# A change to a kernel

A Trainium2 kernel in raw Bass. Each change is traced through the code before it is run; then its result is given, and at the end why.

## The inputs

From the reference program:

~~~python
kernel_name = 'mk_seq_preln_d1_jaxref_r8_09df77'
_drawn_inputs = setup_inputs
def setup_inputs(seed: int=0):
    np.random.seed(seed)
    _w = jnp.asarray
    def _L0_attn_setup():
        import jax, jax.numpy as jnp
        import numpy as np
        HIDDEN = 512
        HEADS = 32
        D_K = HIDDEN // HEADS
        key = jax.random.key(seed)
        ks = jax.random.split(key, 5)
        scale = 1.0 / np.sqrt(HIDDEN)
        x = jax.random.normal(ks[0], (2, 256, HIDDEN), dtype=jnp.float32)
        w_q = jax.random.uniform(ks[1], (HIDDEN, HIDDEN), jnp.float32, -scale, scale)
        w_k = jax.random.uniform(ks[2], (HIDDEN, HIDDEN), jnp.float32, -scale, scale)
        w_v = jax.random.uniform(ks[3], (HIDDEN, HIDDEN), jnp.float32, -scale, scale)
        w_o = jax.random.uniform(ks[4], (HIDDEN, HIDDEN), jnp.float32, -scale, scale)
        return {'x': x, 'w_q': w_q, 'w_k': w_k, 'w_v': w_v, 'w_o': w_o}
    _L0_attn_in = _L0_attn_setup()
    def _L0_ffn_setup():
        import jax, jax.numpy as jnp
        import numpy as np
        import math
        SQRT7 = math.sqrt(7.0)
        EPS = 1e-05
        def int4_quant(x):
            beta = jnp.mean(jnp.abs(x), axis=-1, keepdims=True)
            x_q = jnp.clip(jnp.round(x * SQRT7 / (beta + EPS)), -8, 7)
            return x_q * (beta * SQRT7) / SQRT7
        def int8_quant(x):
            gamma = jnp.max(jnp.abs(x), axis=-1, keepdims=True)
            x_q = jnp.clip(jnp.round(x * 127.0 / (gamma + EPS)), -128, 127)
            return x_q * gamma / 127.0
        def bitlinear(x, w, scale):
            w_mean = jnp.mean(jnp.abs(w))
            w_q = jnp.clip(jnp.round(w / (w_mean + EPS)), -1.0, 1.0)
            w_eff = w_q * w_mean * scale
            return jnp.einsum('...i,oi->...o', x, w_eff)
        key = jax.random.key(seed)
        ks = jax.random.split(key, 4)
        H, I = (512, 1376)
        B, S = (2, 256)
        x = jax.random.normal(ks[0], (B, S, H), dtype=jnp.float32)
        w_gate = jax.random.uniform(ks[1], (I, H), jnp.float32, -1.0, 1.0) / np.sqrt(H)
        w_up = jax.random.uniform(ks[2], (I, H), jnp.float32, -1.0, 1.0) / np.sqrt(H)
        w_down = jax.random.uniform(ks[3], (H, I), jnp.float32, -1.0, 1.0) / np.sqrt(I)
        ones = jnp.ones((1,), jnp.float32)
        return {'x': x, 'w_gate': w_gate, 'w_up': w_up, 'w_down': w_down, 's_gate': ones, 's_up': ones, 's_down': ones}
    _L0_ffn_in = _L0_ffn_setup()
    _d = {'L0_attn_x': _L0_attn_in['x'], 'L0_attn_w_q': _L0_attn_in['w_q'], 'L0_attn_w_k': _L0_attn_in['w_k'], 'L0_attn_w_v': _L0_attn_in['w_v'], 'L0_attn_w_o': _L0_attn_in['w_o'], 'L0_ffn_w_gate': _L0_ffn_in['w_gate'], 'L0_ffn_w_up': _L0_ffn_in['w_up'], 'L0_ffn_w_down': _L0_ffn_in['w_down'], 'L0_ffn_s_gate': _L0_ffn_in['s_gate'], 'L0_ffn_s_up': _L0_ffn_in['s_up'], 'L0_ffn_s_down': _L0_ffn_in['s_down']}
    _x0 = _d['L0_attn_x']
    _d['L0_attn_x'] = jax.random.normal(jax.random.fold_in(jax.random.key(seed), 1), (2, 1024, 512), dtype=_x0.dtype)
    del _x0
    return _d
def setup_inputs(seed=0):
    import zlib
    import numpy as np
    out = dict(_drawn_inputs(seed))
    spreads = {}
    factors = {}
    for name, (base, spread) in spreads.items():
        noise = np.random.default_rng([zlib.crc32(name.encode()), seed]).standard_normal(out[name].shape)
        drawn = base * np.exp(spread * noise) if base else spread * noise
        out[name] = jnp.asarray(drawn.astype(out[name].dtype))
    for name, factor in factors.items():
        out[name] = (out[name] * factor).astype(out[name].dtype)
    return out
~~~

## The kernel

This version passes the check below. Parts that the changes do not touch are left out, as marked.

~~~python
from contextlib import ExitStack
import numpy as np
import concourse.bass as bass
from concourse import mybir
ALU = mybir.AluOpType
ACT = mybir.ActivationFunctionType
AX = mybir.AxisListType
F32 = mybir.dt.float32
BF16 = mybir.dt.bfloat16
FP16 = mybir.dt.float16
I32 = mybir.dt.int32
I16 = mybir.dt.int16
P = 128
BATCH, SEQ, HID = 2, 1024, 512
HEADS, DK = 32, 16
INTER = 1376
LN_EPS = 1e-5
Q_EPS = 1e-5
SQRT7 = float(np.sqrt(7.0))
MAGIC = 12582912.0
INT_BIAS = 16384.0
MAGIC16 = MAGIC + INT_BIAS
TOK = BATCH * SEQ
TILES = TOK // P
BT = SEQ // P
KT = HID // P
SH = P // DK
SUPERS = BATCH * HEADS // SH
SPB = HEADS // SH
GH = 4
HALF = 512
KEYT = SEQ // P
STEPS = 4 * KEYT
EARLY_TRANSPOSES = {4: 8, 5: 10, 6: 12, 7: 14}
AHEAD = 16
SIDE = 64
PAIRS = SH // 2
ROWS = 3 * DK
AUG = ROWS + 2
AUX_HIGH, AUX_LOW = 32768.0, 8.0
HALF_RANGE = 32768.0
EXPONENT = 0x7F800000
IT = (INTER + P - 1) // P
ILAST = INTER - (IT - 1) * P
MEAN_BANK = (7, 6, 7)
WEIGHT_LOADS = (13, 18, 23)
WEIGHT_SUMS = (14, 19, 24)
WEIGHT_MEANS = (16, 21, 26)
WEIGHT_ROUNDS = (17, 22, 27)
JOBS = 4 * SUPERS
UNITS = 4 * SUPERS
UNIT_ITEMS = 32
SUP_ITEMS = 4 * UNIT_ITEMS
JOBS_AHEAD = 6
S_BANKS, T_BANK, T_BANKS, AV_BANK = 3, 3, 3, 6
X_SCALE = 1024.0
W_SCALE = 16.0
CHAIN = (1, 0, 2)
NORM_BANK = (7, 6, 3)
CHUNKS = ((0, 512), (512, 512), (1024, INTER - 1024))
NCH = len(CHUNKS)
WCOL = KT * INTER
DCOL = IT * HID
XRING = 8
TAIL = 16
def build(nc, x, wqT, wkT, wvT, woT, wgT, wuT, wdT, s_gate, s_up, s_down, out):
    ctx = ExitStack()
    with ctx:
        def sb(name, shape, dt):
            return ctx.enter_context(nc.sbuf_tensor(name, shape, dt))
        def sem(name):
            return ctx.enter_context(nc.semaphore(name))
        parts_d = nc.dram_tensor("parts_d", [SUPERS, 2, SH, 2, DK, SEQ], FP16, kind="Internal").ap()
        att_d = nc.dram_tensor("att_d", [BATCH, 2 * DK, SH, SPB, SEQ], F32, kind="Internal").ap()
        rden_d = nc.dram_tensor("rden_d", [BATCH, SH, SPB, SEQ], F32, kind="Internal").ap()
        XV = sb("XV", [P, 4, 4096], F32)
        QK = sb("QK", [P, 2, PAIRS, 2, SEQ], FP16)
        PB = sb("PB", [P, 3, GH, HALF], F32)
# ... lines 79 to 83 left out
        OS = sb("OS", [P, 2, HALF], F32)
# ... lines 85 to 101 left out
        sqsum = sb("sqsum", [P, 3], F32)
        sqtot = sb("sqtot", [P, 3], F32)
        rnorm = sb("rnorm", [P, 3], F32)
        qkscale = sb("qkscale", [P, 3], F32)
        wscale = sb("wscale", [P, 3], F32)
        vback = sb("vback", [P, 2], F32)
        expscale = sb("expscale", [P, 3], F32)
        wsum = sb("wsum", [P, 3, 4], F32)
        wtot = sb("wtot", [P, 3], F32)
        wmean = sb("wmean", [P, 3], F32)
        wrec = sb("wrec", [P, 3], F32)
        wfac = sb("wfac", [P, 3], F32)
        gu = sb("gu", [P, 3], F32)
        srow = sb("srow", [1, 3], F32)
        scal = sb("scal", [P, 3], F32)
        wfd = sb("wfd", [P, 1], F32)
        magic = sb("magic", [P, 1], F32)
        magic16 = sb("magic16", [P, 1], F32)
        bsum = sb("bsum", [P, 4], F32)
        bq = sb("bq", [P, 2, 3], F32)
        agu = sb("agu", [P, 2, 3], F32)
        hmx = sb("hmx", [P, 2, 4], F32)
        hm = sb("hm", [P, 2, 4], F32)
        fbag = sb("fbag", [P, TILES, 2], F32)
        frstd = sb("frstd", [P, TILES], F32)
        def xin(t):
            if t < 4:
                return PB[:, 0, t]
            if t < BT:
                return XV[:, 3, (t - 4) * HID:(t - 3) * HID]
            return XV[:, 2, (t - BT) * HID:(t - BT + 1) * HID]
        xnr = PB[:, 1]
        tern = [tg[:, :, :].rearrange("p k n -> p (k n)"), tu[:, :, :].rearrange("p k n -> p (k n)"),
                td[:, :, :].rearrange("p k n -> p (k n)")]
        QUARTERS = (INTER, INTER, DCOL // 4)
        DQ = DCOL // 4
        def raw(w, q):
            n = QUARTERS[w]
            return XV[:, (0, 3)[q // 2], q % 2 * n:(q % 2 + 1) * n]
        def ternq(w, q):
            n = (WCOL, WCOL, DCOL)[w] // 4
            return tern[w][:, q * n:(q + 1) * n]
# ... lines 144 to 157 left out
        xqT = vgb[:, 1024:2048].rearrange("p (s k t) -> p s k t", s=2, k=KT)
        qiT = PB[:, 2].rearrange("p h n -> p (h n)").bitcast(BF16)[:, 0:2 * IT * P].rearrange(
            "p (s k t) -> p s k t", s=2, k=IT)
        wraw = [t[:, :, :].rearrange("p k n -> p (k n)").bitcast(F32)[:, 0:KT * HID].rearrange("p (k n) -> p k n", k=KT)
                for t in (td, tu)] + [wo[:, :, :]]
        wv = PB[:, 2].rearrange("p h n -> p (h n)").bitcast(FP16).rearrange("p (a k n) -> p a k n", a=2, k=KT)
        wpart = [wqk[:, 0], wqk[:, 1], wv]
        xparts = [XV[:, b, :].bitcast(FP16).rearrange("p (a k t) -> p a k t", a=2, k=KT) for b in range(BATCH)]
        crow = OS[0:1, :, :].bitcast(FP16).rearrange("p r n -> p (r n)").rearrange("p (r n) -> p r n", r=2)
        ps = ctx.enter_context(nc.psum_tensor("ps", [P, 8, 512], F32))
        x_in = [sem(f"x_in{r}") for r in range(TILES)]
        s_in, wo_in = sem("s_in"), sem("wo_in")
        raw_in = [[sem(f"raw_in{w}_{h}") for h in range(2)] for w in range(3)]
        consts, ident_ok, id_zero = sem("consts"), sem("ident_ok"), sem("id_zero")
        bn_step, stats, var_ok, rs_ready = sem("bn_step"), sem("stats"), sem("var_ok"), sem("rs_ready")
        xn_ready, xt_psum, xt_copy = sem("xn_ready"), sem("xt_psum"), sem("xt_copy")
        v_psum, v_copy = sem("v_psum"), sem("v_copy")
        w_abs, w_tot, w_psum, w_fac, w_step = sem("w_abs"), sem("w_tot"), sem("w_psum"), sem("w_fac"), sem("w_step")
        w_round, w_min, w_tern = ([sem(f"{name}{w}") for w in range(3)] for name in ("w_round", "w_min", "w_tern"))
        s_psum3 = sem("s_psum3")
        job_psum, job_copy, job_split, spl_step = sem("job_psum"), sem("job_copy"), sem("job_split"), sem("spl_step")
        parts_out = [sem(f"parts_out{r}") for r in range(2)]
        k_stack, q_stack = sem("k_stack"), [sem(f"q_stack{h}") for h in range(2)]
        aux_set, aux_in = sem("aux_set"), sem("aux_in")
        wn_in, wn_sum, wn_psum, wn_tot = [sem(f"wn_in{w}") for w in range(3)], sem("wn_sum"), sem("wn_psum"), sem("wn_tot")
        wn_pow, wn_step, wn_scale, es_ready = sem("wn_pow"), sem("wn_step"), sem("wn_scale"), sem("es_ready")
        w_high, w_low, xl_ready, v_back = sem("w_high"), sem("w_low"), sem("xl_ready"), sem("v_back")
        vg_ready, vg_ones = sem("vg_ready"), sem("vg_ones")
        s_psum, s_used = sem("s_psum"), sem("s_used")
        nm_ready, nm_step, nm_parts = sem("nm_ready"), sem("nm_step"), sem("nm_parts")
        rows_psum, rows_used = sem("rows_psum"), sem("rows_used")
        nm_in = [sem(f"nm_in{r}") for r in range(2)]
        st_psum, probs, av_done = sem("st_psum"), sem("probs"), sem("av_done")
        os_copy, os_out = sem("os_copy"), [sem(f"os_out{r}") for r in range(2)]
        den_in = [sem(f"den_in{b}") for b in range(2)]
        num_in = [sem(f"num_in{b}") for b in range(2)]
        rdn_in = [sem(f"rdn_in{b}") for b in range(2)]
# ... lines 195 to 200 left out
        h_ready, hm_step, hs_ready, y_ready = sem("h_ready"), sem("hm_step"), sem("hs_ready"), sem("y_ready")
        hmx_ready, hw_ready, agu_ready, gu_step, magic_set = (sem("hmx_ready"), sem("hw_ready"), sem("agu_ready"),
                                                              sem("gu_step"), sem("magic_set"))
        qt_psum, qt_copy, d_psum, o_ready = sem("qt_psum"), sem("qt_copy"), sem("d_psum"), sem("o_ready")
        out_done = [sem(f"out_done{r}") for r in range(4)]
        scal_ok, down_zero, waits_carried = sem("scal_ok"), sem("down_zero"), sem("waits_carried")
        block = ctx.enter_context(nc.Block())
        def own_wait(eng, semaphore, value):
            eng.wait_ge(semaphore, value)
            eng.sem_inc(waits_carried, 1)
        def first(n, limit):
            return isinstance(n, int) and n < limit
        def step_items(step):
            found = []
            for j in range(4):
                n = (step + AHEAD) * 4 + j
                found.append((n // SUP_ITEMS, n % SUP_ITEMS // UNIT_ITEMS, n % UNIT_ITEMS))
            return found
        def item_at(sup, unit, k):
            return sup * SUP_ITEMS + unit * UNIT_ITEMS + k
        def item_of(k):
            return k // 8, k // 4 % 2, 1 - k % 2, k // 2 % 2
        def av_bank(unit):
            return AV_BANK + unit % 2
        def job_of(n):
            return n // 4, 1 - n % 4 // 2, n % 2
        def job_bank(n):
            return AV_BANK + (n + 1) % 2
        def job_pieces(unit, r):
            cuts = (0, 0, 0, 0, 3, 6, 8, 10, 12) if unit in WEIGHT_MEANS else (0, 0, 0, 2, 4, 6, 8, 10, 12)
            return range(cuts[r], cuts[r + 1])
        def job_in(unit):
            n = unit + JOBS_AHEAD
            return n if 0 <= unit and n < JOBS else None
        def tile_bank(t):
            return t % 4 if t < BT else 6 + t % 2
# ... lines 237 to 247 left out
        PRODUCTS = ((0, 0), (0, 1), (1, 0))
        def pe_tile_values(pe, t, k):
# ... lines 250 to 258 left out
            for m, (a, b) in enumerate(PRODUCTS):
                last = nc.tensor.matmul(ps[:, 4 + t % 2, :], xparts[t // BT][:, a, k, t % BT * P:(t % BT + 1) * P],
                                        wv[:, b, k, :], start=(k == 0 and m == 0), stop=(k == KT - 1 and m == 2))
            if k == KT - 1:
                last.then_inc(v_psum, 1)
        def pe_mean(pe, w):
            pe.wait_ge(w_tot, w + 1)
            pe.wait_ge(rows_used, WEIGHT_MEANS[w] + 2)
            nc.tensor.matmul(ps[:, MEAN_BANK[w], 8 * w:8 * w + 1], ones[:], wtot[:, w:w + 1], start=True, stop=True)\
                .then_inc(w_psum, 1)
        def pe_norm(pe, w):
            pe.wait_ge(wn_sum, CHAIN.index(w) + 1)
            nc.tensor.matmul(ps[:, NORM_BANK[w], w:w + 1], ones[:], sqsum[:, w:w + 1], start=True, stop=True)\
                .then_inc(wn_psum, 1)
# ... lines 273 to 343 left out
        def pe_av(pe, sup, step):
# ... lines 345 to 347 left out
            if kt == 0:
                if unit % 2 == 0:
                    pe.wait_ge(vg_ready, sup * 2 + (set_ + 1))
                if job_in(at - 1):
                    pe.wait_ge(job_copy, job_in(at - 1) + 1)
# ... lines 353 to 361 left out
            def item(step, j):
                ahead, unit, k = step_items(step)[j]
                if not (last and ahead):
                    pe_scores(pe, sup + ahead, unit, k)
# ... lines 366 to 390 left out
        def out_bank(t):
            return t % 2 if t < BT else 0
        def pe_attention_out(pe, t, groups=range(SPB)):
            for g in groups:
                if g == 0:
# ... lines 396 to 399 left out
                    elif t < BT:
                        pe.wait_ge(x2_ready, max(1, t - 1))
                    else:
                        pe.wait_ge(x2_ready, t)
# ... lines 404 to 407 left out
        def pe_xq_transpose(pe, t):
            pe.wait_ge(xq_ready, t + 1)
            if t >= 2:
                pe.wait_ge(qt_copy, (t - 1) * 2)
            dst = ps[:, 1, :].bitcast(BF16)
            for k in range(KT):
                last = nc.tensor.transpose(dst[:, k * P:(k + 1) * P], xh16[:, t % 2, k * P:(k + 1) * P], identb[:])
            last.then_inc(xq_psum, 1)
# ... lines 416 to 437 left out
        def pe_down(pe, t):
            pe.wait_ge(qt_copy, t * 2 + 2)
            if t >= 1:
                pe.wait_ge(o_ready, t)
            for k in range(IT):
                n = P if k < IT - 1 else ILAST
                last = nc.tensor.matmul(ps[:, 7, :], qiT[0:n, t % 2, k, :], td[0:n, k, :],
                                        start=(k == 0), stop=(k == IT - 1))
            last.then_inc(d_psum, 1)
        def tile_at(t):
            return 0 <= t < TILES
        @block.tensor
        def _(pe):
# ... lines 451 to 472 left out
            def items(n):
                for k in range(item, item + n):
                    pe_scores(pe, 0, k // UNIT_ITEMS, k % UNIT_ITEMS)
                return item + n
# ... lines 477 to 492 left out
            for w in range(3):
                pe.wait_ge(w_tern[w], 4)
            pe.wait_ge(w_fac, 3)
            pe_xq_transpose(pe, 0)
            for p in range(TILES + 1):
# ... lines 498 to 504 left out
                if tile_at(p + 1):
                    pe_xq_transpose(pe, p + 1)
                if p + 2 >= BT and tile_at(p + 2):
                    pe_attention_out(pe, p + 2)
                if tile_at(p - 1):
                    pe_down(pe, p - 1)
        def act_tile_copy(act, t):
            b = t // BT
            act.wait_ge(xt_psum, t + 1)
            nc.scalar.activation(xparts[b][:, 0, :, t % BT * P:(t % BT + 1) * P],
                                 ps[:, tile_bank(t), :].rearrange("p (k t) -> p k t", k=KT), ACT.Copy, scale=X_SCALE)\
                .then_inc(xt_copy, 1)
        def act_value_copy(act, t):
            act.wait_ge(v_psum, t + 1)
            if t == 0:
                act.wait_ge(v_back, 1)
            nc.scalar.activation(XV[:, 3 - t // BT, t % BT * HID:(t % BT + 1) * HID], ps[:, 4 + t % 2, :], ACT.Copy,
                                 scale=vback[:, 1:2])\
                .then_inc(v_copy, 1)
        def act_job(act, n):
            act.wait_ge(job_psum, n + 1)
            if n >= 2:
                act.wait_ge(job_split, n - 1)
            nc.scalar.activation(qk32[:, n % 2, :], ps[:, job_bank(n), :], ACT.Copy,
                                 scale=1.0 / (X_SCALE * W_SCALE)).then_inc(job_copy, 1)
        def act_squares(act, w):
            act.wait_ge(wn_in[w], 16)
            nc.scalar.activation(wpart[w][:, 0].bitcast(BF16), wraw[w], ACT.Square, accum_out=sqsum[:, w:w + 1])\
                .then_inc(wn_sum, 1)
        def act_weights(act, w, c, n):
            act.wait_ge(wn_scale, CHAIN.index(w) + 1)
            act.wait_ge(wn_sum, CHAIN.index(w) + 1)
            nc.scalar.activation(wpart[w][:, 0, :, c:c + n], wraw[w][:, :, c:c + n], ACT.Copy, scale=wscale[:, w:w + 1])\
                .then_inc(w_high, 1)
        def act_abs(act, w, q):
            act.wait_ge(raw_in[w][q // 2], 48 if (w, q // 2) == (2, 1) else 32)
            if w > 0 and q == 0:
                act.wait_ge(w_low, 5)
            if w == 2 and q == 3:
                act.wait_ge(down_zero, 1)
            nc.scalar.activation(ternq(w, q), raw(w, q), ACT.Abs, accum_out=wsum[:, w, q:q + 1]).then_inc(w_abs, 1)
        exp_reg = nc.scalar.alloc_register("exp_reg")
        def act_exp(act, sup, step, i):
            n = sup * 4 * STEPS + 4 * step + i
            at = sup * STEPS + step
            act.wait_ge(st_psum, n + 1)
            if i == 0 and at >= 3:
                act.wait_ge(av_done, at - 2)
            nc.scalar.activation(PB[:, at % 3, 2 * (i % 2) + i // 2, :], ps[:, T_BANK + n % T_BANKS, :],
                                 ACT.Exp, scale=exp_reg).then_inc(probs, 1)
        def act_sums(act, at):
            act.wait_ge(av_done, KEYT * (at + 1))
            act.wait_ge(os_out[at % 2], 16 * (at // 2 + 1))
            nc.scalar.activation(OS[:, at % 2, :], ps[:, av_bank(at), :], ACT.Copy).then_inc(os_copy, 1)
        def act_rows(act, at):
            act.wait_ge(rows_psum, at + 1)
            act.wait_ge(nm_in[at % 2], 32 * (at // 2 + 1))
            nc.scalar.activation(nmT[:, at % 2, :], ps[0:2 * GH, av_bank(at + (1 if at == 0 else 0)), :].bitcast(FP16)[:, 0:HALF],
                                 ACT.Copy).then_inc(rows_used, 1)
        def act_superunit(act, sup, last):
            for step in range(STEPS):
                at, r = sup * 4 + step // KEYT, step % KEYT
                if r == 2 and at + 1 < UNITS:
                    act_rows(act, at + 1)
                act_exp(act, sup, step, 0)
                act_exp(act, sup, step, 1)
                if r == 0 and job_in(at - 1):
                    act_job(act, job_in(at - 1))
                if r == 1 and at > 0:
                    act_sums(act, at - 1)
                act_exp(act, sup, step, 2)
                act_exp(act, sup, step, 3)
                if r in (3, 6):
                    for w in range(3):
                        if at - WEIGHT_SUMS[w] in (0, 1):
                            act_abs(act, w, 2 * (at - WEIGHT_SUMS[w]) + r // 6)
                if last and step in (22, 24):
                    act_abs_x(act, (step - 22) // 2)
            if last:
                act_sums(act, UNITS - 1)
        def act_abs_x(act, t):
            act.wait_ge(xh_ready, t + 1)
            if t >= 4:
                act.wait_ge(xq_ready, t - 3)
            if t >= 1:
                act.wait_ge(x_abs, t)
            nc.scalar.activation(junk, xh[:, t % 2, :], ACT.Abs, scale=1.0 / HID,
                                 accum_out=bsum[:, t % 4:t % 4 + 1]).then_inc(x_abs, 1)
        def act_xq_copy(act, t):
            act.wait_ge(xq_psum, t + 1)
            if t >= 2:
                act.wait_ge(u_psum, (t - 1) * NCH)
            nc.scalar.activation(xqT[:, t % 2].rearrange("p k t -> p (k t)"), ps[:, 1, :].bitcast(I16)[:, 0:HID],
                                 ACT.Copy, bias=-INT_BIAS).then_inc(xq_copy, 1)
        def act_gate(act, t, c):
            n, width = t * NCH + c, CHUNKS[c][1]
            act.wait_ge(g_psum, n + 1)
            if n >= 2:
                act.wait_ge(h_ready, n - 1)
            nc.scalar.activation(rel[:, n % 2, 0:width], ps[:, 2 + n % 2, 0:width], ACT.Relu,
                                 scale=agu[:, t % 2, 0:1]).then_inc(rel_ready, 1)
            act.wait_ge(rel_ready, n + 1)
            nc.scalar.activation(rel[:, n % 2, 0:width], rel[:, n % 2, 0:width], ACT.Square).then_inc(sq_ready, 1)
        def act_inner_round(act, t):
            act.wait_ge(hs_ready, t + 1)
            nc.scalar.activation(hin[:, t % 2, :], hin[:, t % 2, :], ACT.Identity, bias=magic16[:],
                                 scale=hm[:, t % 2, 2:3]).then_inc(y_ready, 1)
        def act_inner_copy(act, t):
# ... lines 613 to 616 left out
            nc.scalar.activation(qiT[:, t % 2, 8:10, :].rearrange("p k t -> p (k t)"), src[:, 4 * P:6 * P],
                                 ACT.Copy, bias=-INT_BIAS)
            nc.scalar.activation(qiT[0:ILAST, t % 2, 10, :], src[0:ILAST, 6 * P:7 * P],
                                 ACT.Copy, bias=-INT_BIAS).then_inc(qt_copy, 1)
            act.wait_ge(qt_psum, t * 2 + 2)
            nc.scalar.activation(qiT[:, t % 2, 0:8, :].rearrange("p k t -> p (k t)"), ps[:, 6, :].bitcast(I16),
                                 ACT.Copy, bias=-INT_BIAS).then_inc(qt_copy, 1)
        @block.scalar
        def _(act):
# ... lines 626 to 642 left out
            act_job(act, 3)
            act_weights(act, 1, 256, 256)
            act_job(act, 4)
            act_job(act, 5)
            act_weights(act, 0, 256, 256)
            for t in range(TILES):
                if t in EARLY_TRANSPOSES:
                    for n in range(2):
                        act_tile_copy(act, EARLY_TRANSPOSES[t] + n)
                act_value_copy(act, t)
                if t == 11:
                    act_rows(act, 0)
            act.wait_ge(es_ready, 1)
            act.reg_load(exp_reg, expscale[0:1, 2:3].bitcast(I32))
            for sup in range(SUPERS):
                act_superunit(act, sup, sup == SUPERS - 1)
            for w in range(3):
                act.wait_ge(w_tern[w], 4)
            act.wait_ge(magic_set, 1)
            act_xq_copy(act, 0)
            for p in range(TILES):
                act_gate(act, p, 0)
                act_gate(act, p, 1)
                if tile_at(p - 1):
                    act_inner_copy(act, p - 1)
                act_gate(act, p, 2)
                if tile_at(p + 1):
                    act_xq_copy(act, p + 1)
                act_inner_round(act, p)
                if tile_at(p + 2):
                    act_abs_x(act, p + 2)
            act_inner_copy(act, TILES - 1)
        def dve_bn(dve, t):
            dve.wait_ge(x_in[t], 16)
            if t >= 4:
                dve.wait_ge(stats, t // 4)
            nc.vector.bn_stats(bst[:, t % 4, :], xin(t)).then_inc(bn_step, 1)
        def dve_stats(dve, j):
            dve.wait_ge(bn_step, j * 4 + 4)
            if j > 0:
                dve.wait_ge(xn_ready, j * 4)
            for r in range(4):
                last = nc.vector.bn_aggr(bag[:, r, :], bst[:, r, :])
            last.then_inc(stats, 1)
        def dve_normalise(dve, t):
            if t % 4 == 0:
                dve.wait_ge(stats, t // 4 + 1)
                dve.wait_ge(rs_ready, t // 4 + 1)
            if t >= 4:
                dve.wait_ge(xt_psum, t - 3)
            nc.vector.tensor_scalar(xnr[:, t % 4, :], xin(t), bag[:, t % 4, 0:1], rstd[:, t % 4:t % 4 + 1],
                                    ALU.subtract, ALU.mult).then_inc(xn_ready, 1)
        def dve_tiles(dve, j):
            for r in range(4):
                dve_bn(dve, j * 4 + r)
            dve_stats(dve, j)
            for r in range(4):
                dve_normalise(dve, j * 4 + r)
        def dve_total(dve, w):
            dve.wait_ge(w_abs, 4 * w + 4)
            nc.vector.reduce_sum(wtot[:, w:w + 1], wsum[:, w, :], AX.X).then_inc(w_tot, 1)
        def dve_factor(dve, w):
            dve.wait_ge(w_psum, w + 1)
            nc.vector.tensor_scalar(wmean[:, w:w + 1], ps[:, MEAN_BANK[w], 8 * w:8 * w + 1], 1.0 / (INTER * HID), None, ALU.mult)\
                .then_inc(w_step, 1)
            dve.wait_ge(w_step, 3 * w + 1)
            nc.vector.tensor_scalar(wrec[:, w:w + 1], wmean[:, w:w + 1], Q_EPS, None, ALU.add).then_inc(w_step, 1)
            nc.vector.tensor_tensor(wfac[:, w:w + 1], scal[:, w:w + 1], wmean[:, w:w + 1], ALU.mult)\
                .then_inc(w_step, 1)
            dve.wait_ge(w_step, 3 * w + 3)
            nc.vector.reciprocal(wrec[:, w:w + 1], wrec[:, w:w + 1]).then_inc(w_fac, 1)
        def dve_total_squares(dve, w):
            c = CHAIN.index(w)
            dve.wait_ge(wn_psum, c + 1)
            nc.vector.tensor_scalar(sqtot[:, w:w + 1], ps[:, NORM_BANK[w], w:w + 1], 1e-30, None, ALU.max).then_inc(wn_tot, 1)
        def dve_scales(dve, w):
            c = CHAIN.index(w)
            own = qkscale[:, w:w + 1]
            dve.wait_ge(wn_pow, c + 1)
            nc.vector.tensor_scalar(own, rnorm[:, w:w + 1], HALF_RANGE / float(np.sqrt(HID)), None, ALU.mult)\
                .then_inc(wn_step, 1)
            dve.wait_ge(wn_step, 2 * c + 1)
            nc.vector.tensor_scalar(own.bitcast(I32), own.bitcast(I32), EXPONENT, None, ALU.bitwise_and).then_inc(wn_step, 1)
            dve.wait_ge(wn_step, 2 * c + 2)
            nc.vector.tensor_scalar(wscale[:, w:w + 1], own, W_SCALE, None, ALU.mult).then_inc(wn_scale, 1)
        def dve_exp_scale(dve):
            nc.vector.tensor_tensor(expscale[:, 0:1], qkscale[:, 0:1], qkscale[:, 1:2], ALU.mult).then_inc(wn_step, 1)
            dve.wait_ge(wn_step, 7)
            nc.vector.reciprocal(expscale[:, 1:2], expscale[:, 0:1]).then_inc(wn_step, 1)
            dve.wait_ge(wn_step, 8)
            nc.vector.tensor_scalar(expscale[:, 2:3], expscale[:, 1:2], 1.0 / float(np.sqrt(DK)), None, ALU.mult)\
                .then_inc(es_ready, 1)
        def dve_v_back(dve):
            dve.wait_ge(wn_scale, 3)
            nc.vector.tensor_scalar(vback[:, 0:1], wscale[:, 2:3], X_SCALE, None, ALU.mult).then_inc(wn_step, 1)
            dve.wait_ge(wn_step, 9)
            nc.vector.reciprocal(vback[:, 1:2], vback[:, 0:1]).then_inc(v_back, 1)
        def dve_weights(dve, w, c, n, order):
            dve.wait_ge(w_high, order)
            nc.vector.scalar_tensor_tensor(out=wpart[w][:, 1, :, c:c + n], in0=wraw[w][:, :, c:c + n], scalar=wscale[:, w:w + 1],
                                           in1=wpart[w][:, 0, :, c:c + n], op0=ALU.mult, op1=ALU.subtract).then_inc(w_low, 1)
        def dve_tile_rest(dve, t):
            dve.wait_ge(xt_copy, t + 1)
            high = xparts[t // BT][:, 0, :, t % BT * P:(t % BT + 1) * P]
            nc.vector.scalar_tensor_tensor(out=xparts[t // BT][:, 1, :, t % BT * P:(t % BT + 1) * P],
                                           in0=ps[:, tile_bank(t), :].rearrange("p (k t) -> p k t", k=KT), scalar=X_SCALE,
                                           in1=high, op0=ALU.mult, op1=ALU.subtract).then_inc(xl_ready, 1)
        def dve_max(dve, sup, unit, k):
            qt, p, side, kh = item_of(k)
# ... lines 752 to 754 left out
            dve.wait_ge(s_psum, at + 1)
            if k == 0 and v >= 2:
                dve.wait_ge(nm_ready, v - 1)
            nc.vector.tensor_reduce(mx[:, v % 2, idx, kh:kh + 1], ps[:, at % S_BANKS, :], AX.X, ALU.max).then_inc(s_used, 1)
            if k == UNIT_ITEMS - 1:
                dve.wait_ge(s_used, at + 1)
                if v >= 2:
                    dve.wait_ge(nm_parts, v - 1)
                nc.vector.tensor_reduce(nm[:, v % 2, :], mx[:, v % 2, :, :], AX.X, ALU.max, negate=True).then_inc(nm_ready, 1)
        def dve_superunit(dve, sup, last):
            for step in range(STEPS):
# ... lines 766 to 778 left out
        def dve_tail(dve):
            nc.vector.tensor_scalar(wfd[:], wfac[:, 2:3], 1.0 / 127.0, None, ALU.mult).then_inc(scal_ok, 1)
            dve.wait_ge(scal_ok, 2)
            nc.vector.tensor_copy(gu[:, 0:2], wfac[:, 0:2]).then_inc(gu_step, 1)
            nc.vector.tensor_scalar(gu[:, 2:3], wfac[:, 1:2], -1.0, None, ALU.mult).then_inc(gu_step, 1)
            dve.wait_ge(gu_step, 2)
            nc.vector.tensor_tensor(gu[:, 2:3], gu[:, 2:3], wfac[:, 1:2], ALU.max).then_inc(gu_step, 1)
            dve.wait_ge(gu_step, 3)
            for t in range(BT):
                dve_x2(dve, t)
                if t == 1:
                    for w in range(3):
                        dve.wait_ge(w_tern[w], 4)
                    dve_centre(dve, 0)
                    dve_centre(dve, 1)
                if t in (4, 5):
                    dve_quant(dve, t - 4)
        def dve_reciprocal(dve, b):
            dve.wait_ge(den_in[b], 16)
            nc.vector.reciprocal(den[:, b, :], den[:, b, :]).then_inc(den_rec, 1)
        def dve_x2(dve, t):
            r, xs = t % 4, xr[:, t % XRING, :]
            dve.wait_ge(o_psum, t + 1)
            dve.wait_ge(xr_in[t % XRING], t // XRING * 16 + 16)
            nc.vector.tensor_tensor(xs, ps[:, out_bank(t), :], xs, ALU.add).then_inc(x2_ready, 1)
            dve.wait_ge(x2_ready, t + 1)
            nc.vector.bn_stats(bst[:, r, :], xs).then_inc(f_bn, 1)
            dve.wait_ge(f_bn, t + 1)
            nc.vector.bn_aggr(fbag[:, t, :], bst[:, r, :]).then_inc(f_stats, 1)
        def dve_centre(dve, t):
            dve.wait_ge(f_stats, t + 1)
            if t >= 2:
                dve.wait_ge(xq_psum, t - 1)
            nc.vector.tensor_scalar(xh[:, t % 2, :], xr[:, t % XRING, :], fbag[:, t, 0:1], None, ALU.subtract).then_inc(xh_ready, 1)
        def dve_quant(dve, t):
            s, r, n = t % 2, t % 4, 4 * t
            mean = bsum[:, r:r + 1]
            dve.wait_ge(x_abs, t + 1)
            dve.wait_ge(f_rs, t + 1)
            nc.vector.tensor_scalar(bq[:, s, 0:1], mean, frstd[:, t:t + 1], Q_EPS, ALU.mult, ALU.add).then_inc(q_step, 1)
            if t >= 2:
                dve.wait_ge(hs_ready, t - 1)
                dve.wait_ge(rel_ready, (t - 1) * NCH)
            nc.vector.tensor_scalar(agu[:, s, :], gu[:], mean, frstd[:, t:t + 1], ALU.mult, ALU.mult).then_inc(agu_ready, 1)
            dve.wait_ge(q_step, n + 1)
            nc.vector.reciprocal(bq[:, s, 1:2], bq[:, s, 0:1]).then_inc(q_step, 1)
# ... lines 825 to 827 left out
            dve.wait_ge(q_step, n + 3)
            nc.vector.tensor_scalar(xh[:, s, :], xh[:, s, :], bq[:, s, 2:3], MAGIC16, ALU.mult, ALU.add).then_inc(q_step, 1)
            dve.wait_ge(q_step, n + 4)
            nc.vector.tensor_scalar(xh[:, s, :], xh[:, s, :], MAGIC16 + 7.0, MAGIC16 - 8.0, ALU.min, ALU.max)\
                .then_inc(xq_ready, 1)
        def dve_inner(dve, t, c):
            n, (at, width) = t * NCH + c, CHUNKS[c]
            chunk = hin[:, t % 2, at:at + width]
            dve.wait_ge(sq_ready, n + 1)
            dve.wait_ge(u_psum, n + 1)
            if c == 0 and t >= 2:
                dve.wait_ge(qt_psum, (t - 1) * 2)
            nc.vector.tensor_tensor(chunk, ps[:, 4 + n % 2, 0:width], rel[:, n % 2, 0:width], ALU.mult).then_inc(h_ready, 1)
            dve.wait_ge(h_ready, n + 1)
            nc.vector.tensor_reduce(hmx[:, t % 2, c:c + 1], chunk, AX.X, ALU.max, apply_absolute_value=True)\
                .then_inc(hmx_ready, 1)
        def dve_inner_scale(dve, t):
# ... lines 845 to 847 left out
            if t >= 2:
                dve.wait_ge(o_ready, t - 1)
                dve.wait_ge(y_ready, t - 1)
            nc.vector.tensor_reduce(top, hmx[:, s, 0:NCH], AX.X, ALU.max).then_inc(hm_step, 1)
            dve.wait_ge(hm_step, n + 1)
            nc.vector.tensor_scalar(h[:, 0:1], top, agu[:, s, 2:3], Q_EPS, ALU.mult, ALU.add).then_inc(hm_step, 1)
            nc.vector.tensor_scalar(h[:, 3:4], top, agu[:, s, 2:3], wfd[:, 0:1], ALU.mult, ALU.mult).then_inc(hw_ready, 1)
            dve.wait_ge(hm_step, n + 2)
            nc.vector.reciprocal(h[:, 1:2], h[:, 0:1]).then_inc(hm_step, 1)
            dve.wait_ge(hm_step, n + 3)
            nc.vector.tensor_scalar(h[:, 2:3], h[:, 1:2], agu[:, s, 1:2], 127.0, ALU.mult, ALU.mult).then_inc(hs_ready, 1)
        def dve_out(dve, t):
            dve.wait_ge(d_psum, t + 1)
            dve.wait_ge(hw_ready, t + 1)
            if t >= 2:
                dve.wait_ge(out_done[(t - 2) % 4], xr_count(t - 2, (t - 2) % 4))
            nc.vector.scalar_tensor_tensor(out=outt[:, t % 2, :], in0=ps[:, 7, :], scalar=hm[:, t % 2, 3:4],
                                           in1=xr[:, t % XRING, :], op0=ALU.mult, op1=ALU.add).then_inc(o_ready, 1)
        def xr_count(t, r):
            return (t - r) * 4 + 16
        @block.vector
        def _(dve):
# ... lines 870 to 929 left out
            for p in range(TILES + 2):
                if tile_at(p - 2):
                    dve_out(dve, p - 2)
                if p >= 1 and tile_at(p + 1):
                    dve_quant(dve, p + 1)
                if p == 2:
# ... lines 936 to 944 left out
        def cast(out_, in_):
            return nc.gpsimd.tensor_scalar(out_, in_, 1.0, 0.0, ALU.mult, ALU.add)
        def pool_split_job(pool, n):
            s = n % 2
            own_wait(pool, job_copy, n + 1)
            if n >= 2:
                own_wait(pool, parts_out[s], 32 * (n // 2))
            cast(spl[:, s, 0, :], qk32[:, s, :]).then_inc(spl_step, 1)
            own_wait(pool, spl_step, n + 1)
            nc.gpsimd.tensor_tensor(spl[:, s, 1, :], qk32[:, s, :], spl[:, s, 0, :], ALU.subtract).then_inc(job_split, 1)
        def pool_split_max(pool, sup, unit):
            s = unit % 2
            n = sup * 12 + unit * 3
            own_wait(pool, nm_ready, sup * 4 + (unit + 1))
            if sup * 4 + unit >= 1:
                own_wait(pool, rows_psum, sup * 4 + unit)
            v = nm[:, s, :].rearrange("p (q h) -> p q h", h=2)
            w = nmr[:, s, :].rearrange("p (q h) -> p q h", h=2)
            high = nmb[:, :, :, 0, :].rearrange("p q s h -> p (q s) h")
            low = nmb[:, :, :, 1, :].rearrange("p q s h -> p (q s) h")
            nc.gpsimd.tensor_scalar(high, v, 1.0 / AUX_HIGH, 0.0, ALU.mult, ALU.add).then_inc(nm_step, 1)
            own_wait(pool, nm_step, n + 1)
            nc.gpsimd.tensor_scalar(w, high, AUX_HIGH, 0.0, ALU.mult, ALU.add).then_inc(nm_step, 1)
            own_wait(pool, nm_step, n + 2)
            nc.gpsimd.tensor_tensor(w, v, w, ALU.subtract).then_inc(nm_step, 1)
            own_wait(pool, nm_step, n + 3)
            nc.gpsimd.tensor_scalar(low, w, 1.0 / AUX_LOW, 0.0, ALU.mult, ALU.add).then_inc(nm_parts, 1)
        def pool_values(pool, sup, set_, batch, group):
            if isinstance(batch, int):
                src = XV[:, 3 - batch, :].rearrange("p (k n) -> p k n", k=KEYT)
            else:
                flat = XV[:, 2:4, :].rearrange("p a n -> p (a n)")
                src = flat[:, bass.ds((1 - batch) * 4096, 4096)].rearrange("p (k n) -> p k n", k=KEYT)
            src = src[:, :, bass.ds(group * P + set_ * 64, 64)].rearrange("p k (h d) -> p k h d", h=GH)
            nc.gpsimd.tensor_copy(Vg[:, set_, :, :, 0:DK], src).then_inc(vg_ready, 1)
        def pool_ternary(pool, w, q):
            if q == 0:
                own_wait(pool, w_fac, w + 1)
            own_wait(pool, w_abs, 4 * w + 4)
            nc.gpsimd.tensor_scalar(raw(w, q), raw(w, q), wrec[:, w:w + 1], MAGIC, ALU.mult, ALU.add).then_inc(w_round[w], 1)
            own_wait(pool, w_round[w], q + 1)
            nc.gpsimd.tensor_scalar(ternq(w, q), raw(w, q), MAGIC, 1.0, ALU.subtract, ALU.min).then_inc(w_min[w], 1)
            own_wait(pool, w_min[w], q + 1)
            nc.gpsimd.tensor_scalar(ternq(w, q), ternq(w, q), -1.0, 1.0, ALU.max, ALU.mult).then_inc(w_tern[w], 1)
        def pool_superunit(pool, sup, batch, group, nbatch, ngroup, last):
            for step in range(0, STEPS, KEYT):
                at = sup * 4 + step // KEYT
                if at + 1 < UNITS:
                    pool_split_max(pool, (at + 1) // 4, (at + 1) % 4)
                if job_in(at - 1):
                    pool_split_job(pool, job_in(at - 1))
                if step == 0:
                    own_wait(pool, av_done, sup * STEPS)
                    pool_values(pool, sup, 1, batch, group)
                if step == 2 * KEYT and not last:
                    own_wait(pool, av_done, sup * STEPS + 16)
                    pool_values(pool, sup + 1, 0, nbatch, ngroup)
                if at == UNITS - 3:
                    pool_att(pool, 0)
                    pool_att(pool, 1)
                for w in range(3):
                    if at - WEIGHT_ROUNDS[w] in (0, 1):
                        for q in range(2 * (at - WEIGHT_ROUNDS[w]), 2 * (at - WEIGHT_ROUNDS[w]) + 2):
                            pool_ternary(pool, w, q)
                if at == WEIGHT_ROUNDS[1] + 1:
                    own_wait(pool, w_tern[1], 4)
                    nc.gpsimd.memset(XV[ILAST:P, 3, 2 * DQ - HID:2 * DQ], 0.0).then_inc(down_zero, 1)
                    pool.wait_ge(down_zero, 1)
        def pool_att(pool, t):
            b, at = t // BT, t % BT * P
            if t == 0:
                pool.wait_ge(num_in[0], 16)
                pool.wait_ge(rdn_in[0], 64)
                for w in range(3):
                    pool.wait_ge(w_tern[w], 4)
            if t == BT:
                pool.wait_ge(num_in[1], 16)
                pool.wait_ge(rdn_in[1], 64)
            if t >= 2:
                own_wait(pool, o_psum, t - 1)
            nc.gpsimd.tensor_tensor(att[:, t % 2, :, :], num[b][:, :, at:at + P], rdn[:, b, :, at:at + P], ALU.mult)\
                .then_inc(att_ready, 1)
        def pool_rstd(pool, t):
            r = t % 4
            own_wait(pool, f_stats, t + 1)
            nc.gpsimd.tensor_scalar(vpe[:, r:r + 1], fbag[:, t, 1:2], LN_EPS, 1.0, ALU.add, ALU.mult).then_inc(f_var, 1)
            own_wait(pool, f_var, t + 1)
            nc.gpsimd.tensor_tensor(frstd[:, t:t + 1], vpe[:, r:r + 1], expo[:, r:r + 1], ALU.pow).then_inc(f_rs, 1)
        @block.gpsimd
        def _(pool):
            g = nc.gpsimd
            g.memset(expo[:], -0.5).then_inc(consts, 1)
            g.memset(ident[:], 0.0).then_inc(id_zero, 1)
            pool.wait_ge(id_zero, 1)
            g.affine_select(out=ident[:], in_=ident[:], compare_op=ALU.not_equal, fill=1.0, base=0,
                            pattern=[[-1, P]], channel_multiplier=1).then_inc(ident_ok, 1)
            g.memset(ones[:], 1.0).then_inc(consts, 1)
            g.memset(magic[:], MAGIC).then_inc(consts, 1)
            g.memset(magic16[:], MAGIC16).then_inc(magic_set, 1)
            pool.wait_ge(consts, 1)
            def rstds(j):
                own_wait(pool, stats, j + 1)
                if not first(j, 1):
                    own_wait(pool, xn_ready, j * 4)
                g.tensor_scalar(vpe[:], bag[:, :, 1], LN_EPS, 1.0, ALU.add, ALU.mult).then_inc(var_ok, 1)
                own_wait(pool, var_ok, j + 1)
                g.tensor_tensor(rstd[:], vpe[:], expo[:], ALU.pow).then_inc(rs_ready, 1)
            for m in (identb, identh):
                g.memset(m[:], 0.0).then_inc(id_zero, 1)
            pool.wait_ge(id_zero, 3)
            for m in (identb, identh):
                g.affine_select(out=m[:], in_=m[:], compare_op=ALU.not_equal, fill=1.0, base=0,
                                pattern=[[-1, P]], channel_multiplier=1).then_inc(ident_ok, 1)
            g.memset(Vg[:, :, :, :, :], 1.0).then_inc(vg_ones, 1)
            g.memset(crow[:, 0, :], AUX_HIGH).then_inc(aux_set, 1)
            g.memset(crow[:, 1, :], AUX_LOW).then_inc(aux_set, 1)
            rstds(0)
            rstds(1)
            def norm_root(w):
                own_wait(pool, wn_tot, CHAIN.index(w) + 1)
                g.tensor_tensor(rnorm[:, w:w + 1], sqtot[:, w:w + 1], expo[:, 0:1], ALU.pow).then_inc(wn_pow, 1)
            norm_root(1)
# ... lines 1067 to 1074 left out
            rstds(3)
            own_wait(pool, vg_ones, 1)
            own_wait(pool, v_copy, BT)
            pool_values(pool, 0, 0, 0, 0)
            own_wait(pool, vg_ready, 1)
            pool_split_max(pool, 0, 0)
            own_wait(pool, v_copy, TILES)
            for sup in range(SUPERS):
                pool_superunit(pool, sup, sup // SPB, sup % SPB, (sup + 1) // SPB, (sup + 1) % SPB, sup == SUPERS - 1)
# ... lines 1084 to 1087 left out
        def sp_parts_out(sp, n):
            sup, qk, half = job_of(n)
            sp.wait_ge(job_split, n + 1)
            for part in range(2):
                dst = parts_d[sup, qk, :, part, :, half * HALF:(half + 1) * HALF]
                sp.dma_start(dst, spl[:, n % 2, part, :]).then_inc(parts_out[n % 2], 16)
        def sp_stack(sp, sup, qk, start, n, landed):
            heads = parts_d[sup, qk].rearrange("(p s) a d t -> s (a d) p t", s=2)
            for side in range(2):
                at = side * SIDE
                high, both = heads[side, 0:DK, :, start:start + n], heads[side, :, :, start:start + n]
                for first_row, src in ((0, high), (DK, both)) if qk == 0 else ((0, both), (2 * DK, high)):
                    rows = src.shape[0]
                    sp.dma_start(QK[at + first_row:at + first_row + rows, sup % 2, :, qk, start:start + n], src)\
                        .then_inc(landed, 16)
        def sp_stack_k(sp, sup):
            for r in range(2):
                sp.wait_ge(parts_out[r], sup * 64 + 32)
            if sup >= 2:
                sp.wait_ge(st_psum, (sup - 1) * 4 * STEPS)
            sp_stack(sp, sup, 1, 0, SEQ, k_stack)
        def sp_stack_q(sp, sup, half):
            sp.wait_ge(parts_out[half], sup * 64 + 64)
            sp_stack(sp, sup, 0, half * HALF, HALF, q_stack[half])
        def sp_aux_rows(sp, buf):
            sp.wait_ge(aux_set, 2)
            for side in range(2):
                for r in range(2):
                    row = side * SIDE + ROWS + r
                    sp.dma_start(QK[row:row + 1, buf, :, 1, :],
                                 crow[:, r, :].unsqueeze(1).broadcast_to([1, PAIRS, SEQ])).then_inc(aux_in, 16)
        def sp_max_rows(sp, at):
            sup, unit = at // 4, at % 4
            set_, half = unit // 2, unit % 2
            sp.wait_ge(rows_used, at + 1)
            for side in range(2):
                row = side * SIDE + ROWS
                sp.dma_start(QK[row:row + 2, sup % 2, 2 * set_:2 * set_ + 2, 0, half * HALF:(half + 1) * HALF],
                             nmT[side * GH:(side + 1) * GH, at % 2, :]).then_inc(nm_in[half], 16)
        def sp_sums_out(sp, at):
            unit, batch, group = at % 4, at // 4 // SPB, at // 4 % SPB
            gl, half = unit // 2, unit % 2
            dst = att_d[batch, :, gl * GH:(gl + 1) * GH, group, half * HALF:(half + 1) * HALF]
            sp.wait_ge(os_copy, at + 1)
            sp.dma_start(dst.rearrange("x h t -> h x t"), OS[:, at % 2, :]).then_inc(os_out[at % 2], 16)
        def sp_superunit(sp, sup, last):
            for unit in range(4):
# ... lines 1135 to 1140 left out
                if at + 1 < UNITS:
                    sp_max_rows(sp, at + 1)
                if unit == 0 and not last:
                    sp_stack_k(sp, sup + 1)
                if unit in (1, 2) and not last:
# ... lines 1146 to 1160 left out
        def sp_den_in(sp, b):
            sp.dma_start(den[:, b, :], att_d[b, DK, :, :, :].rearrange("h g (c t) -> (h g c) t", t=256))\
                .then_inc(den_in[b], 16)
        def sp_rden_out(sp, b):
            sp.wait_ge(den_rec, b + 1)
            sp.dma_start(rden_d[b].rearrange("h g (c t) -> (h g c) t", t=256), den[:, b, :]).then_inc(rden_out, 16)
        def sp_rdn_in(sp, b):
            sp.wait_ge(rden_out, 16 * b + 16)
            for g in range(SPB):
                sp.dma_start(rdn[:, b, g, :], rden_d[b, :, g, :].unsqueeze(0).broadcast_to([DK, SH, SEQ]))\
                    .then_inc(rdn_in[b], 16)
        def sp_num_in(sp, b):
            sp.dma_start(num[b], att_d[b, 0:DK].rearrange("x h g t -> (x h) g t")).then_inc(num_in[b], 16)
        def sp_tail_loads(sp):
            sp.wait_ge(job_split, 4 * SUPERS)
            for r in range(2):
                sp.wait_ge(os_out[r], 32 * SPB + 16)
            sp_den_in(sp, 0)
            sp_num_in(sp, 0)
            for g in range(SPB):
                sp.dma_start(wo[:, g, :], woT[g * P:(g + 1) * P, :].rearrange("(h d) n -> d h n", d=DK)).then_inc(wo_in, 16)
        def sp_residual_loads(sp):
            for t in range(XRING):
                sp.dma_start(xr[:, t, :], x[t * P:(t + 1) * P, :]).then_inc(xr_in[t], 16)
        def sp_weight_half(sp, w, h):
            if w == 0:
                if h == 0:
                    sp.wait_ge(job_psum, 4 * SPB)
                else:
                    sp.wait_ge(vg_ready, 2 * SPB)
            else:
                sp.wait_ge(w_tern[w - 1], 2 * h + 2)
            if w < 2:
                for q in (2 * h, 2 * h + 1):
                    sp.dma_start(raw(w, q), (wgT, wuT)[w][q * P:(q + 1) * P, :]).then_inc(raw_in[w][h], 16)
                return
            w = wdT[0:(IT - 1) * P, :].rearrange("(k p) n -> p k n", p=P)
# ... lines 1198 to 1219 left out
            def tiles(j):
                for t in range(4 * j, 4 * j + 4):
                    sp.dma_start(xin(t), xt[:, t, :]).then_inc(x_in[t], 16)
            def weights(w):
                src = (wqT, wkT, wvT)[w]
                sp.dma_start(wraw[w], src.rearrange("(k p) n -> p k n", p=P)).then_inc(wn_in[w], 16)
# ... lines 1226 to 1261 left out
_WEIGHTS = {"wqT": "L0_attn_w_q", "wkT": "L0_attn_w_k", "wvT": "L0_attn_w_v", "woT": "L0_attn_w_o",
            "wgT": "L0_ffn_w_gate", "wuT": "L0_ffn_w_up", "wdT": "L0_ffn_w_down"}
_SCALES = {"s_gate": "L0_ffn_s_gate", "s_up": "L0_ffn_s_up", "s_down": "L0_ffn_s_down"}
def kernel(**inputs):
# ... lines 1266 to 1274 left out
    args = {name: nc.dram_tensor(name, a.shape, mybir.dt.from_np(a.dtype), kind="ExternalInput").ap()
            for name, a in arrays.items()}
    out = nc.dram_tensor("out", (TOK, HID), F32, kind="ExternalOutput").ap()
# ... lines 1278 to 1281 left out
~~~

## The check

Each version is built for the chip and then run in the instruction-level simulator with its race detector on. The run must end, and the outputs must be finite and agree with the reference within bounds. A version can fail by a data race, a semaphore race, a deadlock, NaN or inf, wrong values, a read of memory that it has not written, or a refusal by the build. The simulator fills memory that was never written with NaN and refuses most reads of bytes that still belong to an earlier tile.

## Change 1, to the kernel above

~~~diff
--- before.py
+++ after.py
@@ -117,6 +117,7 @@
         wfd = sb("wfd", [P, 1], F32)
         magic = sb("magic", [P, 1], F32)
         magic16 = sb("magic16", [P, 1], F32)
+        magic_neg = sb("magic_neg", [P, 1], F32)
         bsum = sb("bsum", [P, 4], F32)
         bq = sb("bq", [P, 2, 3], F32)
         agu = sb("agu", [P, 2, 3], F32)
@@ -173,7 +174,7 @@
         xn_ready, xt_psum, xt_copy = sem("xn_ready"), sem("xt_psum"), sem("xt_copy")
         v_psum, v_copy = sem("v_psum"), sem("v_copy")
         w_abs, w_tot, w_psum, w_fac, w_step = sem("w_abs"), sem("w_tot"), sem("w_psum"), sem("w_fac"), sem("w_step")
-        w_round, w_min, w_tern = ([sem(f"{name}{w}") for w in range(3)] for name in ("w_round", "w_min", "w_tern"))
+        w_round, w_tern = ([sem(f"{name}{w}") for w in range(3)] for name in ("w_round", "w_tern"))
         s_psum3 = sem("s_psum3")
         job_psum, job_copy, job_split, spl_step = sem("job_psum"), sem("job_copy"), sem("job_split"), sem("spl_step")
         parts_out = [sem(f"parts_out{r}") for r in range(2)]
@@ -543,6 +544,11 @@
             if w == 2 and q == 3:
                 act.wait_ge(down_zero, 1)
             nc.scalar.activation(ternq(w, q), raw(w, q), ACT.Abs, accum_out=wsum[:, w, q:q + 1]).then_inc(w_abs, 1)
+        def act_ternary(act, w, q):
+            if w == 0 and q == 0:
+                act.wait_ge(magic_set, 2)
+            act.wait_ge(w_round[w], q + 1)
+            nc.scalar.activation(ternq(w, q), raw(w, q), ACT.Sign, bias=magic_neg[:]).then_inc(w_tern[w], 1)
         exp_reg = nc.scalar.alloc_register("exp_reg")
         def act_exp(act, sup, step, i):
             n = sup * 4 * STEPS + 4 * step + i
@@ -574,10 +580,12 @@
                     act_sums(act, at - 1)
                 act_exp(act, sup, step, 2)
                 act_exp(act, sup, step, 3)
-                if r in (3, 6):
+                if r in (4, 6):
                     for w in range(3):
                         if at - WEIGHT_SUMS[w] in (0, 1):
                             act_abs(act, w, 2 * (at - WEIGHT_SUMS[w]) + r // 6)
+                        if at - WEIGHT_ROUNDS[w] in (0, 1):
+                            act_ternary(act, w, 2 * (at - WEIGHT_ROUNDS[w]) + r // 6)
                 if last and step in (22, 24):
                     act_abs_x(act, (step - 22) // 2)
             if last:
@@ -658,7 +666,6 @@
                 act_superunit(act, sup, sup == SUPERS - 1)
             for w in range(3):
                 act.wait_ge(w_tern[w], 4)
-            act.wait_ge(magic_set, 1)
             act_xq_copy(act, 0)
             for p in range(TILES):
                 act_gate(act, p, 0)
@@ -977,15 +984,11 @@
                 src = flat[:, bass.ds((1 - batch) * 4096, 4096)].rearrange("p (k n) -> p k n", k=KEYT)
             src = src[:, :, bass.ds(group * P + set_ * 64, 64)].rearrange("p k (h d) -> p k h d", h=GH)
             nc.gpsimd.tensor_copy(Vg[:, set_, :, :, 0:DK], src).then_inc(vg_ready, 1)
-        def pool_ternary(pool, w, q):
+        def pool_round(pool, w, q):
             if q == 0:
                 own_wait(pool, w_fac, w + 1)
             own_wait(pool, w_abs, 4 * w + 4)
             nc.gpsimd.tensor_scalar(raw(w, q), raw(w, q), wrec[:, w:w + 1], MAGIC, ALU.mult, ALU.add).then_inc(w_round[w], 1)
-            own_wait(pool, w_round[w], q + 1)
-            nc.gpsimd.tensor_scalar(ternq(w, q), raw(w, q), MAGIC, 1.0, ALU.subtract, ALU.min).then_inc(w_min[w], 1)
-            own_wait(pool, w_min[w], q + 1)
-            nc.gpsimd.tensor_scalar(ternq(w, q), ternq(w, q), -1.0, 1.0, ALU.max, ALU.mult).then_inc(w_tern[w], 1)
         def pool_superunit(pool, sup, batch, group, nbatch, ngroup, last):
             for step in range(0, STEPS, KEYT):
                 at = sup * 4 + step // KEYT
@@ -1005,9 +1008,10 @@
                 for w in range(3):
                     if at - WEIGHT_ROUNDS[w] in (0, 1):
                         for q in range(2 * (at - WEIGHT_ROUNDS[w]), 2 * (at - WEIGHT_ROUNDS[w]) + 2):
-                            pool_ternary(pool, w, q)
-                if at == WEIGHT_ROUNDS[1] + 1:
+                            pool_round(pool, w, q)
+                if at == WEIGHT_ROUNDS[1] + 2:
                     own_wait(pool, w_tern[1], 4)
+                    own_wait(pool, vg_ready, 2 * (at // 4) + 2)
                     nc.gpsimd.memset(XV[ILAST:P, 3, 2 * DQ - HID:2 * DQ], 0.0).then_inc(down_zero, 1)
                     pool.wait_ge(down_zero, 1)
         def pool_att(pool, t):
@@ -1041,6 +1045,7 @@
             g.memset(ones[:], 1.0).then_inc(consts, 1)
             g.memset(magic[:], MAGIC).then_inc(consts, 1)
             g.memset(magic16[:], MAGIC16).then_inc(magic_set, 1)
+            g.memset(magic_neg[:], -MAGIC).then_inc(magic_set, 1)
             pool.wait_ge(consts, 1)
             def rstds(j):
                 own_wait(pool, stats, j + 1)
~~~

### Trace

1. The diff, hunk by hunk.
 - `magic_neg`, an SBUF [P,1] F32 tensor, is added.
 - The `w_min` semaphores go; `w_round` and `w_tern` stay.
 - `act_ternary` is new: it waits `magic_set` 2 (only for w=0, q=0) and `w_round[w]` q+1, reads `raw(w, q)` and `magic_neg`, writes `ternq(w, q)` and increments `w_tern[w]`.
 - In `act_superunit`, r in (3, 6) becomes (4, 6), and ternary calls are added at `WEIGHT_ROUNDS`.
 - The late wait on `magic_set` 1 goes.
 - `pool_ternary` becomes `pool_round`, with one instruction.
 - The `XV` memset moves from unit 23 to unit 24 and gains a `vg_ready` wait.
 - A memset of `magic_neg` increments `magic_set`.

2. Values. `raw` holds MAGIC + n after Pool's mult and add, in fp32, for a small integer n. The old pair gave max(min(n, 1), -1). The new one gives Sign(1.0*raw - MAGIC). The Trainium skill states the affine as one fused multiply-add before the function, so its argument is exactly n and the result is -1, 0 or 1. Does n=0 come out as zero? Sign(0) is 0, and the argument is an exact +0. Padded rows of the down weight are 0, so they round to MAGIC and give 0. The bf16 output holds all three values exactly.

3. Operand legality. `bias=magic_neg[:]` is a per-partition fp32 pointer, the form `act_inner_round` uses with `magic16`. `raw` is SBUF fp32 and `ternq` is SBUF bf16 or a similar narrow type, already an ACT output in `act_abs`. Sign has no bias restriction stated. The new tensor itself holds 4 bytes per partition.

4. `magic_set`. Two Pool memsets give increments 1 and 2. ACT waits for 2 before its first ternary, so the full count covers both tensors whatever their finishing order. The removed wait for 1 protected `magic16` in `act_inner_round`. That runs after unit 31 on ACT, while the wait for 2 stands in ACT's unit 17. Both tensors are therefore covered, and no printed wait for 1 remains that either increment could meet.

5. Loop placement. r=4 gives r // 6 = 0 and r=6 gives 1, so the q indices are 0,1 then 2,3. For w=0, abs runs in units 14 and 15 and ternary in 17 and 18. For w=1: 19, 20 and 22, 23. For w=2: 24, 25 and 27, 28. Each `w_tern[w]` ends at 4 and each `w_round[w]` at 4. The last abs of a weight stays at r=6, so `w_abs` reaches 4w+4 as early as before.

6. Hazards on `ternq`. `act_abs` writes the region as scratch, then `act_ternary` writes it on the same engine. Is the first write complete? Pool waits `w_abs` 4*w+4 before rounding, and ACT waits `w_round[w]` q+1, so the semaphore chain closes the write-after-write. Readers on PE wait `w_tern[w]` 4, now incremented by the actual writer.

7. Hazards on `raw`. Pool rounds in place after all four abs reads. ACT reads after `w_round[w]`; with q=0 it needs 1. Could a later round satisfy this early? Consecutive Pool instructions may overlap between cores, but completion needs all eight cores, and each core works in order, so round q completes no earlier than round q-1. For the next load, SP waits `w_tern[w - 1]` 2*h+2. For h=0 that is 2, after ACT's q=0 and q=1 reads; for h=1 it is 4. ACT is strict FIFO per the Trainium skill (TensorE: Matmul & The Clock Gate), so the count names the right quarters. The load follows the last reader.

8. Deadlock for w=0, unit 17. ACT at r=4 waits `w_round[0]` 1. Pool in unit 17 first runs `pool_split_max` for unit 18: `nm_ready` 19 and `rows_psum` 18, from scores computed two units ahead (AHEAD=16 steps). Then comes `pool_split_job` 22: `job_copy` 23, which ACT issued at r=0 of unit 17, and `parts_out[0]` 352, which is eleven jobs (0 to 20) at 32. Then `w_fac` 1. None needs ACT beyond r=4.

9. When does `w_fac` rise? `pe_mean` waits `rows_used` 18, which is ACT's unit 16, r=2. The DVE placement is in a left-out part of `dve_superunit`. The printed evidence is that `job_pieces` starts only at r=4 in units of `WEIGHT_MEANS`, and job 22 uses bank 6+23%2=7, the mean's own bank 7. So the mean is meant to be consumed in unit 16, before ACT's unit 17 r=4.

10. Middle and last rounds. Unit 18: Pool also waits `av_done` 4*32+16=144, meaning all av steps through unit 17. ACT has issued exps of unit 18 up to r=4 before it stops, so PE can reach 144. Unit 22 needs 176=22*8 and unit 28 needs 224=28*8; the same reasoning applies. Job 23 in Pool's unit 18 needs `parts_out[1]` 352, the jobs up to 21, which Pool split in unit 16.

11. SP side. `sp_max_rows` for unit 19 waits `rows_used` 20, from ACT's unit 18 r=2. With `WEIGHT_LOADS` 18, the halves of w=1 wait `w_tern[0]` 2 (ACT 17, r=6) and 4 (ACT 18, r=6). Placement within `sp_superunit` is partly left out. Could SP hold back something ACT needs by unit 18 r=6? The stack of q half 1 depends on Pool's job 23, and Pool does not wait for a ternary there. The needed max rows for unit 18 were sent in the prior unit. No printed cycle appears. The first abs of w=1 is in unit 19 r=4, after both counts.

12. Memset at unit 24. It touches partitions 96 to 127, columns 2304 to 2816 of `XV` slot 3. `raw(1, 3)` covers columns 1376 to 2752 there, so it overlaps. Pool waits `w_tern[1]` 4, from ACT's unit 23 r=6, which follows the last read and Pool's own rounding. The w=2 load of the last chunk is left out in part; ILAST=96 is its row limit, and the memset's rows begin at 96. `act_abs(2, 3)` runs in unit 25 r=6 and waits `down_zero` 1 from Pool's unit 24, so the move is not too late.

13. The added wait, `vg_ready` 2*6+2=14. `vg_ready` is 1 after the prologue, then 2*sup+2 after `pool_values(sup, 1)`. At sup 6, step 0 that call stands just before the memset, so 14 is reached. Slot 3 is the batch 0 values, whose last copy was count 8. No hang.

14. Tail. `pool_att(0)` at unit 29 waits `w_tern[2]` 4, from ACT's unit 28. DVE's `dve_centre(0)` waits the same. ACT's `act_abs_x(0)` is at step 22, unit 30, after its ternaries, so ACT does not wait for itself. The residual load's guard and the aliases of `xr` are left out, so nothing is claimed of them. No printed line still uses `w_min`.

15. Weighing. No fault is found. The riskiest new access is ACT's read of `raw(w, q)` across three engines: the rounding is ordered by `act.wait_ge(w_round[w], q + 1)` and the overwrite by `sp.wait_ge(w_tern[w - 1], 2 * h + 2)`. What uncertainty remains is the unseen placement of `dve_factor` and the weight loads against ACT's new in-loop wait. The forecast is a pass.

Verdict before the run: it passes the check (chance of passing: 88 in 100).

### Result

The version passed the check. It also gave the right result on a Trainium2 chip.

## Why change 1 passed

A near version failed with a data race:

~~~text
RaceCondition: Serialization hazard (Pool instruction with Q7 core 6 writing SBUF partitions 96-111 then Pool instruction with Q7 core 0 writing SBUF partitions 96-111): the earlier instruction is Pool instruction #216 and engine Pool is only synchronized with Pool instructions through #214 when the current instruction issues; two Q7 cores both reading, or both writing, the same 16 SBUF partitions at the same time can corrupt data and hang the Pool engine (seen on trn2 hardware). Make the Pool engine wait for the earlier instruction's completion before it issues the current one.
Earlier instruction:
[cut]
~~~

From that version to this one:

~~~diff
--- before.py
+++ after.py
@@ -1012,4 +1012,5 @@
                 if at == WEIGHT_ROUNDS[1] + 2:
                     own_wait(pool, w_tern[1], 4)
+                    own_wait(pool, vg_ready, 2 * (at // 4) + 2)
                     nc.gpsimd.memset(XV[ILAST:P, 3, 2 * DQ - HID:2 * DQ], 0.0).then_inc(down_zero, 1)
                     pool.wait_ge(down_zero, 1)
~~~

The fragile place is the Pool memset of `XV[ILAST:P, 3, ...]`. ILAST is 96 and cores count from the operand's start partition, so core 0 writes partitions 96-111. In unit 24 the Pool instruction just before it is the `tensor_copy` of `pool_values(pool, 6, 1, ...)`. It writes all 128 partitions of `Vg`, so there core 6 writes 96-111. The message states the rule: Pool must wait for the earlier instruction before another core reads the same 16 partitions that it reads, or writes the same 16 partitions that it writes. The GPSIMD skill page adds that consecutive Pool instructions are no barrier between cores.

In the starting kernel the memset followed `pool_ternary`, whose last Pool instruction incremented `w_tern[1]`. `own_wait(pool, w_tern[1], 4)` was therefore a wait on Pool's own work. After the change ACT makes that increment, and the memset sits behind `pool_values`, so this wait no longer covers Pool's latest instruction.

The near version differs only by lacking `own_wait(pool, vg_ready, 2 * (at // 4) + 2)`. Its message, core 6 then core 0 on 96-111 with Pool synchronized only through #214, fits that pair; #216 is likely the `Vg` copy. With the line, the value is 14: one copy in the prologue, twelve in superunits 0 to 5, and this one.

The trace in hindsight. The forecast was right, but the trace did not reach the real risk. Step 13 found the value 14 and the call "just before the memset", yet tested the new wait only for a hang, never for what it orders. Step 12 treated the memset as a matter of columns and rows and did not ask which cores write partitions 96 to 127. Step 15 named ACT's read of `raw(w, q)` as the riskiest access; the near run shows the Pool pair was.

Step 9 is false where it says `job_pieces` "starts only at r=4": the longer cuts give `range(0, 3)` at r=3. Steps 9, 11 and 14 rested partly on left-out lines; for the simulated build and the chip run, the pass settles the placement of the weight factor, the weight loads and the tail.

To carry over. When the increment a Pool wait relies on moves to another engine, or a Pool instruction starting at a partition other than 0 moves, find the Pool instructions now before it that Pool is not yet synchronized with, and check that a wait or an explicit drain covers their completion before a different core uses the same 16 partitions, both reading or both writing.
